# A change to a kernel

A Trainium2 kernel in raw Bass for eight cores. Each change is traced through the code before it is run; then its result is given, and at the end why.

## The inputs

From the reference program:

~~~python
kernel_name = 'mk_xattn_ffn_d2_seqx_r8_8f30dc'
~~~

The reference program's inputs, by name, type and shape, before any split over the cores:

~~~text
x: float32 [8, 128, 512]
ctx_4096: float32 [8, 128, 512]
mask_Bx1x4096_ff1: float32 [8, 1, 512]
mask_1x1xSxS2_ff0: float32 [1, 1, 128, 128]
L0_xattn_Wq: float32 [64, 128]
L0_xattn_bq: float32 [64]
L0_xattn_Wk: float32 [64, 128]
L0_xattn_bk: float32 [64]
L0_xattn_Wv: float32 [64, 128]
L0_xattn_bv: float32 [64]
L0_xattn_Wo: float32 [128, 64]
L0_xattn_bo: float32 [128]
L0_ffn_w_gate: float32 [1376, 512]
L0_ffn_w_up: float32 [1376, 512]
L0_ffn_w_down: float32 [512, 1376]
L1_xattn_Wq: float32 [4096, 512]
L1_xattn_Wk: float32 [1024, 512]
L1_xattn_Wv: float32 [1024, 512]
L1_xattn_Wo: float32 [512, 4096]
L1_xattn_q_norm_w: float32 [128]
L1_xattn_k_norm_w: float32 [128]
L1_ffn_w12: float32 [1024, 512]
L1_ffn_b12: float32 [1024]
L1_ffn_w3: float32 [512, 512]
L1_ffn_b3: float32 [512]
~~~

## The kernel

This version passes the check below. Parts that the changes do not touch are left out, as marked.

~~~python
from contextlib import ExitStack
import concourse.bass as bass
from concourse import mybir
F32 = mybir.dt.float32
FR = mybir.dt.float32r
ACT = mybir.ActivationFunctionType
ALU = mybir.AluOpType
AX_X = mybir.AxisListType.X
CORES = 8
P = 128
D = 512
KC = D // P
EPS = 1e-5
H0, DH0 = 8, 8
E0 = H0 * DH0
STACK = 32
NPATCH = D // P
MASKED = -1e30
# ... lines 19 to 22 left out
STREAM = (["k0", "k1", "v0", "g0", "u0", "g1", "u1", "d0", "g2", "u2", "d1", "d2", "v1", "q0", "q1"]
          + [n for g in range(2, KVH) for n in ([f"q{g}"] + [f"o{g - 3}"] * (g > 2))]
          + [f"o{g}" for g in range(KVH - 3, KVH)] + ["G", "U", "D"])
AT = {name: i for i, name in enumerate(STREAM)}
WHOLE = ("k0", "k1", "v0", "v1")
WIDTH = {"g2": LASTW, "u2": LASTW}
PARTS = {"d2": -(-LASTW // P)}
STAGES = 13
def used(name):
    return AT[name] + 1
def turned_parts(n):
    return n + 1 + (n >= NBLK - 1)
DOWN = ["d0", "d1", "d2"]
GATE = ["g0", "g1", "g2"]
UP = ["u0", "u1", "u2"]
# ... lines 38 to 43 stand in the diff
def build(nc, A, out):
    with ExitStack() as ctx:
        def alloc(stack):
            return lambda name, shape, dt=F32: stack.enter_context(nc.sbuf_tensor(name, shape, dt))
        ps = ctx.enter_context(nc.psum_tensor("ps", [P, 8, 512], F32))
        g_ = alloc(ctx)
        stage = g_("stage", [P, STAGES, KC, D])
        x = g_("x", [P, D])
        xn = g_("xn", [P, D])
        hT = g_("hT", [P, KC, P])
# ... lines 54 to 60 stand in the diff
        k_raw = g_("k_raw", [P, KVH, HD])
        k_norm = g_("k_norm", [P, KVH, HD])
        kT = g_("kT", [P, KVH, P])
        v = g_("v", [P, KVH, HD])
        ksum = g_("ksum", [P, KVH])
        kvar = g_("kvar", [P, KVH])
        krstd = g_("krstd", [P, KVH])
        norm_w = g_("norm_w", [P, 3])
        ones = g_("ones", [1, P])
        ones_r = g_("ones_r", [1, P], FR)
# ... lines 71 to 106 stand in the diff
            bias_in = a_("bias_in", [1, 3 * D])
            bias_hi = a_("bias_hi", [1, 3 * D], FR)
            bias_lo = a_("bias_lo", [1, 3 * D], FR)
            silu = a_("silu", [P, 2, D])
            gated = a_("gated", [P, 2, D])
            gT = a_("gT", [P, 2, KC, P])
# ... lines 113 to 116 left out
            qvar = a_("qvar", [P, GROUP])
            rq = a_("rq", [P, GROUP])
            prob = a_("prob", [P, 2, GROUP, P])
            negmax = a_("negmax", [P, 2, GROUP])
            den = a_("den", [P, 2, GROUP])
# ... lines 122 to 135 stand in the diff
            s_done masked_ready negmax_ready exp_ready rden_ready pn_ready p_turned pT_ready
            pv_done oT_ready
# ... lines 138 to 152 stand in the diff
            return AT[name] % STAGES
        def chunk_in(eng, name):
            eng.wait_ge(w_in[slot_of(name)], 16 * (AT[name] // STAGES + 1))
        block = ctx.enter_context(nc.Block())
# ... lines 157 to 165 stand in the diff
                if c >= STAGES:
                    sp.wait_ge(S["chunk_used"], c - STAGES + 1)
# ... lines 168 to 207 stand in the diff
            pool.wait_ge(S["kvar_ready"], 1)
            V.tensor_tensor(krstd[:], kvar[:], neghalf[:], ALU.pow).then_inc(S["krstd_ready"], 1)
            pool.wait_ge(S["krstd_ready"], 1)
            V.tensor_tensor(k_norm[:], k_raw[:], krstd[:].unsqueeze(2).broadcast_to([P, KVH, HD]), ALU.mult)\
             .then_inc(S["knorm_ready"], 1)
            ln_power(2)
            for s in range(STEPS):
# ... lines 215 to 217 left out
                if 1 <= s <= KVH:
                    g = s - 1
                    pool.wait_ge(S["rden_ready"], g + 1)
                    V.tensor_tensor(prob[:, g % 2], prob[:, g % 2],
                                    rden[:, g % 2].unsqueeze(2).broadcast_to([P, GROUP, P]), ALU.mult)\
                     .then_inc(S["pn_ready"], 1)
                if s in BIAS_STEPS:
                    i = BIAS_STEPS.index(s)
                    cols = slice(i * D, (i + 1) * D)
                    pool.wait_ge(S["bias_hi_ready"], i + 1)
                    V.tensor_tensor(bias_lo[:, cols], bias_in[:, cols], bias_hi[:, cols].bitcast(F32), ALU.subtract)\
                     .then_inc(S["bias_lo_ready"], 1)
            ln_power(3)
        @block.scalar
# ... lines 232 to 277 stand in the diff
                copy(hT[:], heads(LN_BANK)).then_inc(S["hT_ready"], 1)
            def gate(n, bank, w=D):
                act.wait_ge(S["chunk_used"], used(GATE[n]))
                wait(act, S["gated_ready"], n - 1)
                nc.scalar.activation(silu[:, n % 2, :w], ps[:, bank, :w], ACT.Silu).then_inc(S["silu_ready"], 1)
            def gated_evac(n, parts=KC, rows=P):
# ... lines 284 to 286 left out
                m = parts if rows == P else parts - 1
                last = copy(gT[:, n % 2, 0:m], heads(GT_BANK)[:, 0:m])
                if rows < P:
                    last.then_inc(S["gT_ready"], 1)
                    last = copy(gT[:rows, n % 2, m], heads(GT_BANK)[:rows, m])
                last.then_inc(S["gT_ready"], 1)
# ... lines 293 to 300 left out
            for n in range(2):
                act.wait_ge(S["kT_done"], n + 1)
                nc.scalar.activation(kT[:, 4 * n:4 * n + 4], heads(KT_BANKS[n]), ACT.Copy, scale=norm_w[:, 2:3])\
# ... lines 304 to 306 left out
            for s in range(STEPS):
                if 1 <= s <= KVH:
                    g = s - 1
                    act.wait_ge(S["q_turned"], g + 1)
                    wait(act, S["s_done"], g - 1)
                    copy(qT[:, g % 2], heads(QT_BANK)).then_inc(S["qT_ready"], 1)
                if s < KVH:
                    act.wait_ge(S["chunk_used"], used(f"q{s}"))
                    wait(act, S["qsum_ready"], s)
                    nc.scalar.activation(q_sq[:], heads(s % 2), ACT.Square).then_inc(S["sq_ready"], 1)
                if s in BIAS_STEPS:
                    i = BIAS_STEPS.index(s)
                    cols = slice(i * D, (i + 1) * D)
                    act.wait_ge(S["att_in"], 32)
                    copy(bias_hi[:, cols], bias_in[:, cols]).then_inc(S["bias_hi_ready"], 1)
                    if s == BIAS_STEPS[-1]:
                        copy(ones_r[:], ones[:]).then_inc(S["bias_hi_ready"], 1)
                if 1 <= s <= KVH:
                    act.wait_ge(S["negmax_ready"], g + 1)
                    for h in range(GROUP):
                        e = nc.scalar.activation(prob[:, g % 2, h], prob[:, g % 2, h], ACT.Exp,
                                                 bias=negmax[:, g % 2, h:h + 1], accum_out=den[:, g % 2, h:h + 1])
                    e.then_inc(S["exp_ready"], 1)
                if 2 <= s <= KVH + 1:
# ... lines 331 to 334 left out
                    copy(oT[:, g % 2], heads(OT_BANK)).then_inc(S["oT_ready"], 1)
            ln_evac(3)
            for j in range(2):
                act.wait_ge(*((S["half_done"], 1) if j == 0 else (S["chunk_used"], used("G"))))
                nc.scalar.activation(silu[:, j, :HALF], ps[:, j, :HALF], ACT.Silu).then_inc(S["silu_ready"], 1)
                act.wait_ge(S["g_turned"], NBLK + j + 1)
                copy(gT[:, 0, 2 * j:2 * j + 2], heads(G1T_BANKS[j])[:, 0:2]).then_inc(S["gT_ready"], 1)
# ... lines 342 to 421 stand in the diff
                wait(dve, S["g_turned"], n - 1)
                V.tensor_tensor(gated[:, n % 2, :w], ps[:, bank, :w], silu[:, n % 2, :w], ALU.mult)\
                 .then_inc(S["gated_ready"], 1)
# ... lines 425 to 431 stand in the diff
            dve.wait_ge(S["ksum_ready"], 1)
            V.tensor_scalar(kvar[:], ksum[:], 1.0 / HD, EPS, ALU.mult, ALU.add).then_inc(S["kvar_ready"], 1)
            gate_up(1, 3)
            gate_up(2, 1, LASTW)
            add_to_x(DOWN_BANK, "d2")
            layer_norm(2)
            dve.wait_ge(S["att_in"], 32)
            for s in range(STEPS):
                if 2 <= s <= KVH + 1:
                    g = s - 2
                    dve.wait_ge(S["p_turned"], g + 1)
                    wait(dve, S["pv_done"], g - 1)
                    V.tensor_copy(pT[:, g % 2], heads(PT_BANK)).then_inc(S["pT_ready"], 1)
                if s < KVH:
                    dve.wait_ge(S["sq_ready"], s + 1)
                    V.tensor_reduce(qsum[:], q_sq[:], AX_X, ALU.add).then_inc(S["qsum_ready"], 1)
                    dve.wait_ge(S["qsum_ready"], s + 1)
                    wait(dve, S["rq_ready"], s)
                    V.tensor_scalar(qvar[:], qsum[:], 1.0 / HD, EPS, ALU.mult, ALU.add).then_inc(S["qvar_ready"], 1)
                if 1 <= s <= KVH:
                    g = s - 1
                    dve.wait_ge(S["s_done"], g + 1)
                    wait(dve, S["p_turned"], g - 1)
                    V.tensor_tensor(prob[:, g % 2], heads(S_BANK), mask1[:].unsqueeze(1).broadcast_to([P, GROUP, P]),
                                    ALU.add).then_inc(S["masked_ready"], 1)
                    dve.wait_ge(S["masked_ready"], g + 1)
                    V.tensor_reduce(negmax[:, g % 2], prob[:, g % 2], AX_X, ALU.max, negate=True)\
                     .then_inc(S["negmax_ready"], 1)
                if s < KVH:
                    dve.wait_ge(S["rq_ready"], s + 1)
                    wait(dve, S["q_turned"], s - 1)
                    V.tensor_tensor(q_norm[:, s % 2], heads(s % 2), rq[:].unsqueeze(2).broadcast_to([P, GROUP, HD]),
                                    ALU.mult).then_inc(S["qnorm_ready"], 1)
                if 1 <= s <= KVH:
                    dve.wait_ge(S["exp_ready"], g + 1)
                    V.reciprocal(rden[:, g % 2], den[:, g % 2]).then_inc(S["rden_ready"], 1)
            add_to_x(WO_BANK, f"o{KVH - 1}")
            layer_norm(3)
            for j in range(2):
                dve.wait_ge(S["silu_ready"], NBLK + j + 1)
                dve.wait_ge(*((S["half_done"], 2) if j == 0 else (S["chunk_used"], used("U"))))
                V.tensor_tensor(gated[:, j, :HALF], ps[:, 2 + j, :HALF], silu[:, j, :HALF], ALU.mult)\
                 .then_inc(S["gated_ready"], 1)
            add_to_x(DOWN_BANK, "D")
# ... lines 476 to 485 stand in the diff
                cols = cols or slice(0, w)
                last = T.matmul(o, src, stage[:rows, slot_of(name), p, cols], start=start, stop=stop)
                if p == PARTS.get(name, KC) - 1 and cols.stop == w:
                    last.then_inc(S["chunk_used"], 1)
                return last
            def kv(name, p):
                i = WHOLE.index(name)
                if p == 0:
# ... lines 494 to 503 stand in the diff
                for k in range(n):
# ... lines 505 to 595 stand in the diff
            def project(name, bank, parts=range(KC), start=True):
                w = WIDTH.get(name, D)
                for k in parts:
                    part(name, k, ps[:, bank, :w], hT[:, k], start and k == 0, k == KC - 1)
            def turn_gated(n, w=D):
# ... lines 601 to 603 left out
                for k in range(-(-w // P)):
                    cols = min(P, w - k * P)
                    last = T.transpose(heads(GT_BANK)[:cols, k], gated[:, n % 2, k * P:k * P + cols], ident[:])
                last.then_inc(S["g_turned"], 1)
            def down(n, start, stop, w=D):
                pe.wait_ge(S["gT_ready"], turned_parts(n))
                parts = -(-w // P)
                for k in range(parts):
                    rows = min(P, w - k * P)
                    part(DOWN[n], k, ps[:, DOWN_BANK], gT[:rows, n % 2, k],
                         start and k == 0, stop and k == parts - 1)
            ln_turn(1)
            kv("v0", 3)
# ... lines 617 to 620 left out
            pe.wait_ge(S["v_copied"], 1)
# ... lines 622 to 630 left out
            for n in range(2):
                turn(KT_BANKS[n], lambda h: k_norm[:, 4 * n + h]).then_inc(S["kT_done"], 1)
            down(2, False, True, LASTW)
            for p in range(3):
                kv("v1", p)
            pe.wait_ge(S["kT_copied"], 2)
            ln_turn(2)
            kv("v1", 3)
            ln_wait(2)
            for s in range(STEPS):
                def output(parts):
                    for h in parts:
                        part(f"o{s - 3}", h, ps[:, WO_BANK], oT[:, (s - 3) % 2, h],
                             s == 3 and h == 0, s == STEPS - 1 and h == GROUP - 1)
                if s < KVH:
                    project(f"q{s}", s % 2, range(KC if s == 1 else 2))
                if 1 <= s <= KVH:
                    g = s - 1
                    pe.wait_ge(S["qnorm_ready"], g + 1)
                    wait(pe, S["qT_ready"], g)
                    turn(QT_BANK, lambda h: q_norm[:, g % 2, h]).then_inc(S["q_turned"], 1)
                if s < KVH and s != 1:
                    project(f"q{s}", s % 2, range(2, KC))
                if 2 <= s <= KVH + 1:
                    g = s - 2
                    pe.wait_ge(S["pn_ready"], g + 1)
                    wait(pe, S["pT_ready"], g)
                    turn(PT_BANK, lambda h: prob[:, g % 2, h]).then_inc(S["p_turned"], 1)
                if s == STEPS - 1:
                    pe.wait_ge(S["bias_hi_ready"], 4)
                    pe.wait_ge(S["bias_lo_ready"], 3)
                    for bank, cols in ((0, slice(0, HALF)), (1, slice(HALF, D)), (2, slice(D, D + HALF)),
                                       (3, slice(D + HALF, 2 * D)), (DOWN_BANK, slice(2 * D, 3 * D))):
                        o = ps[:, bank, :cols.stop - cols.start]
                        T.matmul(o, ones_r[:], bias_hi[:, cols], start=True, stop=False)
                        T.matmul(o, ones_r[:], bias_lo[:, cols], start=False, stop=False)
# ... lines 667 to 670 left out
                if 1 <= s <= KVH:
                    g = s - 1
                    pe.wait_ge(S["qT_ready"], g + 1)
                    wait(pe, S["masked_ready"], g)
                    for h in range(GROUP):
                        last = T.matmul(heads(S_BANK)[:, h], qT[:, g % 2, h], kT[:, g], start=True, stop=True)
                    last.then_inc(S["s_done"], 1)
                if 3 <= s <= KVH:
                    output(range(2))
                if 2 <= s <= KVH + 1:
                    g = s - 2
                    if g == 0:
                        pe.wait_ge(S["v_copied"], 2)
                    pe.wait_ge(S["pT_ready"], g + 1)
                    wait(pe, S["oT_ready"], g)
                    T.matmul(ps[:, OT_BANK], v[:, g], pT[:, g % 2].rearrange("p h n -> p (h n)"), start=True, stop=True)\
# ... lines 687 to 691 left out
            def half_project(name, bank, j):
                for k in range(KC):
                    last = part(name, k, ps[:, bank, :HALF], hT[:, k], False, k == KC - 1,
                                slice(j * HALF, (j + 1) * HALF))
                if j == 0:
                    last.then_inc(S["half_done"], 1)
            def half_turn(j):
                pe.wait_ge(S["gated_ready"], NBLK + j + 1)
                for k in range(2):
                    last = T.transpose(heads(G1T_BANKS[j])[:, k], gated[:, j, k * P:(k + 1) * P], ident[:])
                last.then_inc(S["g_turned"], 1)
            def half_down(j):
                pe.wait_ge(S["gT_ready"], turned_parts(NBLK - 1) + j + 1)
                for k in range(2 * j, 2 * j + 2):
                    part("D", k, ps[:, DOWN_BANK], gT[:, 0, k], False, k == KC - 1)
# ... lines 707 to 714 left out
def kernel(**inputs):
# ... lines 716 to 719 left out
    def stack(w, group, parts):
        o = np.zeros((P,) + w.shape[1:], w.dtype)
        for h in range(4):
            for r in range(parts):
                at = STACK * h + DH0 * r
                o[at:at + DH0] = w[(4 * group + h) * DH0:(4 * group + h + 1) * DH0]
        return o
    wst = np.zeros((P, 4, P), np.float32)
    stack_col = np.zeros((P, 6), np.float32)
    mask_sel = np.zeros((1, P), np.float32)
    for grp in range(2):
        wst[:, 2 * grp] = stack(a["L0_xattn_Wk"], grp, 3).T
        wst[:, 2 * grp + 1] = stack(a["L0_xattn_Wq"], grp, 3).T
        stack_col[:, 2 * grp] = stack(a["L0_xattn_bk"], grp, 3)
        stack_col[:, 2 * grp + 1] = stack(a["L0_xattn_bq"], grp, 3)
        stack_col[3 * DH0::STACK, 2 * grp + 1] = 1.0
    for h in range(4):
        stack_col[STACK * h + DH0:STACK * h + 2 * DH0, 4] = -1.0
        stack_col[STACK * h + 2 * DH0:STACK * h + 3 * DH0, 5] = -1.0
    mask_sel[0, 3 * DH0::STACK] = 1.0
    wo0 = np.zeros((P, 2, P), np.float32)
# ... lines 741 to 776 left out
    for b in range(CORES):
        ctx = a["ctx_4096"][b]
# ... lines 779 to 786 left out
    A = {n[3:]: nc.dram_tensor(n, v.shape, mybir.dt.from_np(v.dtype), kind="ExternalInput").ap()
# ... lines 788 to 792 left out
~~~

## The check

Each version is built for the chip and then run in the instruction-level simulator with its race detector on. The run must end, and the outputs must be finite and agree with the reference within bounds. A version can fail by a data race, a semaphore race, a deadlock, NaN or inf, wrong values, a read of memory that it has not written, or a refusal by the build. The simulator fills memory that was never written with NaN and refuses most reads of bytes that still belong to an earlier tile. The race detector takes semaphore waits and drains, with what follows from them, as order. Queue order serves between TensorE's matmuls and transposes, except in the row-tile case below; on another engine it does not order a compute instruction's write after an earlier compute instruction's read, whatever the distance. It also counts as data races, when nothing orders them, two engines on one PSUM bank and 32-partition quadrant, reads included; two matmuls from different row tiles of one tiling mode into one bank and quadrant; and two Pool instructions in which different Q7 cores both read or both write the same 16 partitions, the cores being counted from each operand's start partition. A wait on an engine's compute instruction covers its earlier compute instructions. Most reads of SBUF or PSUM bytes last written under another tensor's name are refused, padding included.

## Change 1, to the kernel above

~~~diff
--- before.py
+++ after.py
@@ -38,6 +38,7 @@
 HALF = D // 2
 BIAS_STEPS = (3, 4, 5)
 STEPS = KVH + 3
+FILL = 12
 def wait(eng, sem, value):
     if value > 0:
         eng.wait_ge(sem, value)
@@ -54,7 +55,7 @@
         ctxT = g_("ctxT", [P, KC, P])
         ident = g_("ident", [P, P])
         neghalf = g_("neghalf", [P, KVH])
-        stats = g_("stats", [P, 6])
+        stats = g_("stats", [P, 2, 6])
         meanvar = g_("meanvar", [P, 2])
         vareps = g_("vareps", [P, 1])
         rstd = g_("rstd", [P, 1])
@@ -71,36 +72,30 @@
         with ExitStack() as l0:
             a_ = alloc(l0)
             ctx_nat = a_("ctx_nat", [P, D])
-            wst_in = a_("wst_in", [P, 4, P])
-            wst_hi = a_("wst_hi", [P, 4, P], FR)
-            wst_lo = a_("wst_lo", [P, 4, P], FR)
-            stack_col = a_("stack_col", [P, 10])
+            wst = a_("wst", [P, 4, P])
+            stack_col = a_("stack_col", [P, 6])
+            q_sel = a_("q_sel", [P, 1])
+            q_bias = a_("q_bias", [P, 2])
             wv0 = a_("wv0", [P, E0])
             bv0 = a_("bv0", [P, E0])
-            mask_sel_in = a_("mask_sel_in", [1, P])
-            mask_sel = a_("mask_sel", [1, P], FR)
+            sel_rows = a_("sel_rows", [2, P + 1])
             mask_row = a_("mask_row", [1, D])
             mask_step = a_("mask_step", [1, D])
-            mask_bias = a_("mask_bias", [1, D], FR)
-            xn0_hi = a_("xn0_hi", [P, D], FR)
-            xn0_lo = a_("xn0_lo", [P, D], FR)
-            q_stack = a_("q_stack", [P, 2, D], FR)
-            k_stack = a_("k_stack", [P, 2, D], FR)
+            key_rows = a_("key_rows", [2, D])
+            q_stack = a_("q_stack", [P, 2, D])
+            k_stack = a_("k_stack", [P, 2, D])
             v_aug = a_("v_aug", [P, NPATCH, H0, DH0 + 1])
-            smax0 = a_("smax0", [P, 4, 8])
-            work0 = a_("work0", [P, 2, 4, 4, P])
-            pT0 = a_("pT0", [P, 4, 4, P])
-            neg_hi = pT0[:].rearrange("p h s n -> p h (s n)").bitcast(FR)
+            neg_pad = a_("neg_pad", [P, 2, 4, P])
+            pT0 = a_("pT0", [P, 4, 2, 4, P])
             rden0 = a_("rden0", [P, NPATCH, H0])
             o_tile = a_("o_tile", [P, NPATCH, E0])
             gel = a_("gel", [P, 2, P])
-            gel_hi = a_("gel_hi", [P, 2, P], FR)
-            gel_lo = a_("gel_lo", [P, 2, P], FR)
-            wo0_in = a_("wo0_in", [P, 2, P])
-            wo0_hi = a_("wo0_hi", [P, 2, P], FR)
-            wo0_lo = a_("wo0_lo", [P, 2, P], FR)
+            gel_masked = a_("gel_masked", [P, 2, P])
+            wo0 = a_("wo0", [P, 2, P])
             bo0 = a_("bo0", [P, 1])
+            mask_g = a_("mask_g", [P, 2, P])
             mask_b = a_("mask_b", [P, D])
+            zeros = a_("zeros", [P, D], mybir.dt.bfloat16)
         with ExitStack() as l1:
             a_ = alloc(l1)
             mask1 = a_("mask1", [P, P])
@@ -122,14 +117,14 @@
             rden = a_("rden", [P, 2, GROUP])
             pT = a_("pT", [P, 2, GROUP, P])
             oT = a_("oT", [P, 2, GROUP, P])
-        names = """x_in early_in ctxT_in ctx_in mask_in late_in att_in out_written
-            ident_zero ident_ready const_ready
+        names = """x_in wst_in early_in ctxT_in ctx_in value_in late_in att_in out_written
+            ident_zero ident_ready const_ready zeros_ready
             chunk_used
             ln_step ln_rstd xn_ready ln_turned hT_ready
-            col_ready wst_hi_ready wst_lo_ready factor_ready maskb_ready xh_ready xl_ready
-            stack_done neghi_ready stack_ready v0_done v0_ready vaug_ready
-            s0_done max0_ready sub0_ready exp0_ready t0_done t0_ready t0_last_ready pv0_done rden0_ready o0_ready
-            oT0_done gelu_ready gelhi_ready gello_ready wo0_hi_ready wo0_lo_ready wo0_done delta0_ready x_ready
+            sel_zero key_zero wst_ready q_sel_ready q_bias_ready mask_step_ready mask_ready factor_ready
+            k_stack_done q_stack_done k_stack_ready q_stack_ready v0_done v0_ready vaug_ready neg_zero
+            s0_done max0_ready max_done max_ready st0_done exp0_ready pv0_done rden0_ready o0_ready
+            oT0_done gelu_ready gel_ready wo0_done bo_ready xb_ready half0_ready stats_ready x_ready
             k_copied v_copied ksq_ready ksum_ready kvar_ready krstd_ready knorm_ready kT_done kT_copied
             half_done silu_ready gated_ready g_turned gT_ready
             sq_ready qsum_ready qvar_ready rq_ready qnorm_ready q_turned qT_ready
@@ -138,15 +133,19 @@
             bias_hi_ready bias_lo_ready""".split()
         S = {n: ctx.enter_context(nc.semaphore(n)) for n in names}
         w_in = [ctx.enter_context(nc.semaphore(f"w_in{i}")) for i in range(STAGES)]
-        STACKS = ((1, 6), (0, 7), (2, 5), (3, 4))
-        T0_BANK = 4
-        KV_BANK, PV0_BANK, WO0_BANK, OT0_BANK = 6, 7, 4, 5
-        LN_BANK, GT_BANK, DOWN_BANK = 5, 6, 7
+        K0_BANK, Q0_BANK = 4, 6
+        ST_BANKS = 4, 0, 2, 4
+        V0_BANK, PV0_BANK, WO0_BANK, OT0_BANKS = 3, 7, 2, (0, 1)
+        KV_BANKS = 6, 5, 6, 6
+        LN_BANK, GT_BANK, DOWN_BANK = 4, 6, 7
         KT_BANKS = 4, 5
         G1T_BANKS = 6, 4
         QT_BANK, S_BANK, PT_BANK, OT_BANK, WO_BANK = 2, 3, 4, 5, 6
-        scores0 = ps[:, 0:4, :].rearrange("p a (s n) -> p a s n", s=4)
         pv0 = ps[:, PV0_BANK, 0:4 * H0 * (DH0 + 1)].rearrange("p (a h e) -> p a h e", a=NPATCH, h=H0)
+        def pair_cols(q):
+            return slice(2 * P * q, 2 * P * (q + 1))
+        def tiles(bank):
+            return ps[:, bank:bank + 2, :].rearrange("p a (s n) -> p a s n", n=P)
         def heads(bank, n=GROUP):
             return ps[:, bank].rearrange("p (h d) -> p h d", h=n)
         def slot_of(name):
@@ -157,9 +156,12 @@
         @block.sync
         def _(sp):
             sp.dma_start(x[:], A["x"]).then_inc(S["x_in"], 16)
-            for dst, src in ((wst_in[:], A["wst"]), (stack_col[:, 0:6], A["stack_col"]),
-                             (mask_sel_in[:], A["mask_sel"]), (mask_row[:], A["mask"])):
-                sp.dma_start(dst, src).then_inc(S["early_in"], 16)
+            sp.dma_start(wst[:], A["wst"]).then_inc(S["wst_in"], 16)
+            sp.dma_start(stack_col[:], A["stack_col"]).then_inc(S["early_in"], 16)
+            sp.dma_start(mask_row[:], A["mask"]).then_inc(S["early_in"], 16)
+            sp.wait_ge(S["sel_zero"], 1)
+            sp.dma_start(sel_rows[0:1, 0:P], A["mask_sel"]).then_inc(S["early_in"], 16)
+            sp.dma_start(sel_rows[1:2, 1:P + 1], A["mask_sel"]).then_inc(S["early_in"], 16)
             sp.dma_start(ctxT[:], A["ctxT"]).then_inc(S["ctxT_in"], 16)
             def chunk_load(c):
                 name = STREAM[c]
@@ -168,40 +170,49 @@
                 n, w = PARTS.get(name, KC), WIDTH.get(name, D)
                 sp.dma_start(stage[:, slot_of(name), 0:n, :w], A["weights"][c, :, 0:n, :w])\
                   .then_inc(w_in[slot_of(name)], 16)
-            chunk_load(0)
-            sp.dma_start(ctx_nat[:], A["ctx"]).then_inc(S["ctx_in"], 16)
-            for dst, src in ((wv0[:], A["wv0"]), (bv0[:], A["bv0"].partition_broadcast(P)), (wo0_in[:], A["wo0"]),
-                             (bo0[:], A["bo0"]), (norm_w[:, 0:2], A["norm_w"]),
-                             (mask_b[:], A["mask"].rearrange("a s -> (a s)").partition_broadcast(P))):
-                sp.dma_start(dst, src).then_inc(S["late_in"], 16)
-            for c in range(1, STAGES):
+            for c in range(STAGES):
                 chunk_load(c)
             for c in range(STAGES, len(STREAM)):
                 if STREAM[c] == "q0":
-                    sp.wait_ge(S["x_ready"], 1)
+                    sp.wait_ge(S["half0_ready"], 2)
                     sp.dma_start(mask1[:], A["mask1"]).then_inc(S["att_in"], 16)
                     sp.dma_start(bias_in[:], A["bias"]).then_inc(S["att_in"], 16)
                 chunk_load(c)
-            sp.wait_ge(S["x_ready"], 4)
+            sp.wait_ge(S["x_ready"], 3)
             sp.dma_start(out, x[:]).then_inc(S["out_written"], 16)
             sp.wait_ge(S["out_written"], 16)
         @block.gpsimd
         def _(pool):
             V = nc.gpsimd
             V.memset(neghalf[:], -0.5).then_inc(S["const_ready"], 1)
+            V.memset(sel_rows[:], 0.0).then_inc(S["sel_zero"], 1)
+            V.memset(zeros[:], 0.0).then_inc(S["zeros_ready"], 1)
             V.memset(ident[:], 0.0).then_inc(S["ident_zero"], 1)
             V.memset(ones[:], 1.0).then_inc(S["const_ready"], 1)
             V.memset(v_aug[:], 1.0).then_inc(S["vaug_ready"], 1)
             pool.wait_ge(S["ident_zero"], 1)
             V.affine_select(out=ident[:], in_=ident[:], compare_op=ALU.not_equal, fill=1.0, base=0,
                             pattern=[[-1, P]], channel_multiplier=1).then_inc(S["ident_ready"], 1)
+            V.memset(key_rows[:], 1.0).then_inc(S["key_zero"], 1)
             def ln_power(i):
-                pool.wait_ge(S["ln_step"], 3 * i + 3)
+                pool.wait_ge(S["ln_step"], 2 * i + 2)
                 V.tensor_tensor(rstd[:], vareps[:], neghalf[:, 0:1], ALU.pow).then_inc(S["ln_rstd"], 1)
             pool.wait_ge(S["const_ready"], 2)
+            pool.wait_ge(S["wst_in"], 16)
+            V.memset(wst[:].rearrange("p m (h c) -> p m h c", c=STACK)[:, 1::2, :, DH0:3 * DH0], 0.0)\
+             .then_inc(S["wst_ready"], 1)
             ln_power(0)
-            pool.wait_ge(S["wo0_hi_ready"], 1)
-            V.tensor_tensor(wo0_lo[:], wo0_in[:], wo0_hi[:].bitcast(F32), ALU.subtract).then_inc(S["wo0_lo_ready"], 1)
+            pool.wait_ge(S["early_in"], 16 * 4)
+            pool.wait_ge(S["key_zero"], 1)
+            V.tensor_scalar(mask_step[:], mask_row[:], 0.0, -MASKED, ALU.is_gt, ALU.mult).then_inc(S["mask_step_ready"], 1)
+            pool.wait_ge(S["mask_step_ready"], 1)
+            V.tensor_scalar(key_rows[0:1, :], mask_step[:], MASKED, None, ALU.add).then_inc(S["mask_ready"], 1)
+            V.memset(neg_pad[:], 0.0).then_inc(S["neg_zero"], 1)
+            pool.wait_ge(S["late_in"], 16 * 6)
+            V.tensor_scalar(mask_b[:], mask_b[:], bo0[:], None, ALU.mult).then_inc(S["bo_ready"], 1)
+            pool.wait_ge(S["bo_ready"], 1)
+            pool.wait_ge(S["xn_ready"], 2)
+            V.tensor_tensor(x[:], x[:], mask_b[:], ALU.add).then_inc(S["xb_ready"], 1)
             ln_power(1)
             pool.wait_ge(S["k_copied"], 2)
             V.tensor_tensor(k_norm[:], k_raw[:], k_raw[:], ALU.mult).then_inc(S["ksq_ready"], 1)
@@ -232,46 +243,45 @@
         def _(act):
             def copy(o, i):
                 return nc.scalar.activation(o, i, ACT.Copy)
-            act.wait_ge(S["early_in"], 16 * 4)
-            copy(wst_hi[:], wst_in[:]).then_inc(S["wst_hi_ready"], 1)
-            copy(mask_sel[:], mask_sel_in[:]).then_inc(S["wst_hi_ready"], 1)
-            act.wait_ge(S["xn_ready"], 1)
-            copy(xn0_hi[:], xn[:]).then_inc(S["xh_ready"], 1)
-            act.wait_ge(S["col_ready"], 1)
-            for i, (m, bank) in enumerate(STACKS):
-                act.wait_ge(S["stack_done"], i + 1)
-                nc.scalar.activation(neg_hi[:, m], ps[:, bank], ACT.Identity, bias=stack_col[:, 6 + m:7 + m],
-                                     scale=stack_col[:, 4 + m % 2:5 + m % 2]).then_inc(S["neghi_ready"], 1)
+            act.dma_start(ctx_nat[:], A["ctx"]).then_inc(S["ctx_in"], 16)
+            act.dma_start(wv0[:], A["wv0"]).then_inc(S["ctx_in"], 16)
+            act.dma_start(bv0[:], A["bv0"].partition_broadcast(P)).then_inc(S["value_in"], 16)
+            mask_pairs = A["mask"].rearrange("o (q a n) -> o a q n", q=2, a=2)
+            for dst, src in ((mask_b[:], A["mask"].rearrange("a s -> (a s)").partition_broadcast(P)),
+                             (bo0[:], A["bo0"]), (wo0[:], A["wo0"]), (norm_w[:, 0:2], A["norm_w"]),
+                             (mask_g[0:E0], mask_pairs[0, 0].partition_broadcast(E0)),
+                             (mask_g[E0:P], mask_pairs[0, 1].partition_broadcast(E0))):
+                act.dma_start(dst, src).then_inc(S["late_in"], 16)
+            def q_evac(q):
+                for g in range(2):
+                    nc.scalar.activation(q_stack[:, g, pair_cols(q)], ps[:, Q0_BANK + g, pair_cols(q)], ACT.Identity,
+                                         bias=q_bias[:, g:g + 1]).then_inc(S["q_stack_ready"], 1)
             def kv_copy(i):
                 act.wait_ge(S["chunk_used"], used(WHOLE[i]))
                 dst = (k_raw, v)[i // 2][:, 4 * (i % 2):4 * (i % 2) + 4]
-                copy(dst, heads(KV_BANK)).then_inc(S[("k_copied", "v_copied")[i // 2]], 1)
+                copy(dst, heads(KV_BANKS[i])).then_inc(S[("k_copied", "v_copied")[i // 2]], 1)
             def exp0(u):
-                q, half = divmod(u, 2)
-                act.wait_ge(S["sub0_ready"], u + 1)
-                w = work0[:, q, 2 * half:2 * half + 2]
-                nc.scalar.activation(w, w, ACT.Exp, scale=float(DH0) ** -0.5).then_inc(S["exp0_ready"], 1)
-            def evac_t0(u):
-                q, half = divmod(u, 2)
-                for j in range(2):
-                    act.wait_ge(S["t0_done"], 2 * u + j + 1)
-                    wait(act, S["pv0_done"], 4 * (q - 1) + 2 * half + j + 1)
-                    copy(pT0[:, 2 * half + j], heads(T0_BANK + j)).then_inc(S["t0_ready"], 1)
-            act.wait_ge(S["late_in"], 16 * 6)
-            copy(wo0_hi[:], wo0_in[:]).then_inc(S["wo0_hi_ready"], 1)
+                act.wait_ge(S["st0_done"], u + 1)
+                nc.scalar.activation(pT0[:, u], tiles(ST_BANKS[u]), ACT.Exp, scale=float(DH0) ** -0.5)\
+                  .then_inc(S["exp0_ready"], 1)
+            def gelu0(q):
+                act.wait_ge(S["oT0_done"], q + 1)
+                nc.scalar.activation(gel[:, q], ps[:, OT0_BANKS[q], 0:P], ACT.Gelu).then_inc(S["gelu_ready"], 1)
+            act.wait_ge(S["q_bias_ready"], 1)
+            for q in range(2):
+                act.wait_ge(S["q_stack_done"], q + 1)
+                q_evac(q)
+            act.wait_ge(S["max_done"], 1)
+            q_evac(0)
             exp0(0)
-            evac_t0(0)
+            act.wait_ge(S["max_done"], 2)
+            q_evac(1)
             exp0(1)
             exp0(2)
-            evac_t0(1)
+            exp0(3)
+            gelu0(0)
             kv_copy(0)
-            exp0(3)
-            evac_t0(2)
-            act.wait_ge(S["oT0_done"], 1)
-            nc.scalar.activation(gel[:], ps[:, OT0_BANK, 0:2 * P].rearrange("p (s n) -> p s n", s=2), ACT.Gelu)\
-              .then_inc(S["gelu_ready"], 1)
-            act.wait_ge(S["gelu_ready"], 1)
-            copy(gel_hi[:], gel[:]).then_inc(S["gelhi_ready"], 1)
+            gelu0(1)
             kv_copy(1)
             def ln_evac(i):
                 act.wait_ge(S["ln_turned"], i)
@@ -342,80 +352,82 @@
         @block.vector
         def _(dve):
             V = nc.vector
-            def layer_norm(i, between=lambda: None):
-                wait(dve, S["x_ready"], i)
-                V.bn_stats(stats[:], x[:]).then_inc(S["ln_step"], 1)
-                dve.wait_ge(S["ln_step"], 3 * i + 1)
+            def stats_of(i, half):
+                n = D // 2
+                V.bn_stats(stats[:, half], x[:, half * n:(half + 1) * n]).then_inc(S["stats_ready"], 1)
+            def normalize(i, halves=1):
+                dve.wait_ge(S["stats_ready"], 2 * i + 2)
                 V.bn_aggr(meanvar[:], stats[:]).then_inc(S["ln_step"], 1)
-                dve.wait_ge(S["ln_step"], 3 * i + 2)
+                dve.wait_ge(S["ln_step"], 2 * i + 1)
                 V.tensor_scalar(vareps[:], meanvar[:, 1:2], EPS, None, ALU.add).then_inc(S["ln_step"], 1)
-                between()
                 dve.wait_ge(S["ln_rstd"], i + 1)
-                V.tensor_scalar(xn[:], x[:], meanvar[:, 0:1], rstd[:], ALU.subtract, ALU.mult).then_inc(S["xn_ready"], 1)
+                for q in range(2):
+                    V.tensor_scalar(xn[:, pair_cols(q)], x[:, pair_cols(q)], meanvar[:, 0:1], rstd[:],
+                                    ALU.subtract, ALU.mult).then_inc(S["xn_ready"], 1)
+            def layer_norm(i):
+                dve.wait_ge(S["x_ready"], i - 1)
+                for half in range(2):
+                    stats_of(i, half)
+                normalize(i)
             dve.wait_ge(S["x_in"], 16)
-            def early():
-                dve.wait_ge(S["early_in"], 16 * 4)
-                V.tensor_tensor(stack_col[:, 6:10].rearrange("p (a b) -> p a b", b=2),
-                                stack_col[:, 0:4].rearrange("p (a b) -> p a b", b=2),
-                                stack_col[:, 4:6].unsqueeze(1).broadcast_to([P, 2, 2]), ALU.mult)\
-                 .then_inc(S["col_ready"], 1)
-                dve.wait_ge(S["wst_hi_ready"], 1)
-                V.tensor_tensor(wst_lo[:], wst_in[:], wst_hi[:].bitcast(F32), ALU.subtract)\
-                 .then_inc(S["wst_lo_ready"], 1)
-            layer_norm(0, early)
-            V.tensor_scalar(mask_step[:], mask_row[:], 0.0, -MASKED, ALU.is_gt, ALU.mult).then_inc(S["maskb_ready"], 1)
-            dve.wait_ge(S["xh_ready"], 1)
-            V.tensor_tensor(xn0_lo[:], xn[:], xn0_hi[:].bitcast(F32), ALU.subtract).then_inc(S["xl_ready"], 1)
-            dve.wait_ge(S["maskb_ready"], 1)
-            V.tensor_scalar(mask_bias[:], mask_step[:], MASKED, None, ALU.add).then_inc(S["maskb_ready"], 1)
-            for i, (m, bank) in enumerate(STACKS):
-                dve.wait_ge(S["neghi_ready"], i + 1)
-                V.scalar_tensor_tensor((k_stack, q_stack)[m % 2][:, m // 2], ps[:, bank], stack_col[:, m:m + 1],
-                                       pT0[:, m].rearrange("p s n -> p (s n)"), ALU.add, ALU.add).then_inc(S["stack_ready"], 1)
-            def soft0(u):
+            for half in range(2):
+                stats_of(0, half)
+            normalize(0)
+            dve.wait_ge(S["early_in"], 16 * 4)
+            V.scalar_tensor_tensor(q_sel[:], stack_col[:, 4:5], 1.0, stack_col[:, 5:6], ALU.add, ALU.add)\
+             .then_inc(S["q_sel_ready"], 1)
+            dve.wait_ge(S["q_sel_ready"], 1)
+            V.tensor_scalar(q_bias[:], stack_col[:, 1:4:2], q_sel[:], None, ALU.mult).then_inc(S["q_bias_ready"], 1)
+            def k_evac(q):
+                dve.wait_ge(S["k_stack_done"], q + 1)
+                V.tensor_tensor(k_stack[:, :, pair_cols(q)], ps[:, K0_BANK:K0_BANK + 2, pair_cols(q)],
+                                stack_col[:, 0:4:2].unsqueeze(2).broadcast_to([P, 2, 2 * P]), ALU.add)\
+                 .then_inc(S["k_stack_ready"], 1)
+            def max0(u):
                 q, half = divmod(u, 2)
-                s = ps[:, 2 * half:2 * half + 2].rearrange("p a (s n) -> p (a s) n", n=P)
                 dve.wait_ge(S["s0_done"], u + 1)
-                V.tensor_reduce(smax0[:, u], s, AX_X, ALU.max).then_inc(S["max0_ready"], 1)
-                dve.wait_ge(S["max0_ready"], u + 1)
-                V.tensor_tensor(work0[:, q, 2 * half:2 * half + 2].rearrange("p a s n -> p (a s) n"), s,
-                                smax0[:, u].unsqueeze(2).broadcast_to([P, 8, P]), ALU.subtract)\
-                 .then_inc(S["sub0_ready"], 1)
-            def evac_t0(u):
-                q, half = divmod(u, 2)
-                for j in range(2):
-                    dve.wait_ge(S["t0_done"], 2 * u + j + 1)
-                    wait(dve, S["pv0_done"], 4 * (q - 1) + 2 * half + j + 1)
-                    V.tensor_copy(pT0[:, 2 * half + j], heads(T0_BANK + j)).then_inc(S["t0_last_ready"], 1)
-            def out0():
-                dve.wait_ge(S["pv0_done"], 8)
-                V.reciprocal(rden0[:].unsqueeze(3), pv0[:, :, :, DH0:DH0 + 1]).then_inc(S["rden0_ready"], 1)
-                dve.wait_ge(S["rden0_ready"], 1)
-                V.tensor_tensor(o_tile[:].rearrange("p s (h e) -> p s h e", e=DH0), pv0[:, :, :, 0:DH0],
-                                rden0[:].unsqueeze(3).broadcast_to([P, NPATCH, H0, DH0]), ALU.mult)\
+                V.tensor_reduce(neg_pad[:, q].rearrange("p s (h c) -> p h s c", c=STACK)
+                                [:, 2 * half:2 * half + 2, :, 3 * DH0 + 1],
+                                tiles(2 * half), AX_X, ALU.max, negate=True).then_inc(S["max0_ready"], 1)
+            def out0(q):
+                dve.wait_ge(S["pv0_done"], q + 1)
+                both = slice(2 * q, 2 * q + 2)
+                V.reciprocal(rden0[:, both].unsqueeze(3), pv0[:, both, :, DH0:DH0 + 1]).then_inc(S["rden0_ready"], 1)
+                dve.wait_ge(S["rden0_ready"], q + 1)
+                V.tensor_tensor(o_tile[:, both].rearrange("p s (h e) -> p s h e", e=DH0), pv0[:, both, :, 0:DH0],
+                                rden0[:, both].unsqueeze(3).broadcast_to([P, 2, H0, DH0]), ALU.mult)\
                  .then_inc(S["o0_ready"], 1)
-            soft0(0)
-            dve.wait_ge(S["late_in"], 16 * 6)
+            def mask_gel(q):
+                dve.wait_ge(S["gelu_ready"], q + 1)
+                V.tensor_tensor(gel_masked[:, q], gel[:, q], mask_g[:, q], ALU.mult).then_inc(S["gel_ready"], 1)
+            def add0(q):
+                dve.wait_ge(S["wo0_done"], q + 1)
+                V.tensor_tensor(x[:, pair_cols(q)], ps[:, WO0_BANK, pair_cols(q)], x[:, pair_cols(q)], ALU.add)\
+                 .then_inc(S["half0_ready"], 1)
+                dve.wait_ge(S["half0_ready"], q + 1)
+                stats_of(1, q)
             dve.wait_ge(S["vaug_ready"], 1)
+            dve.wait_ge(S["value_in"], 16)
             dve.wait_ge(S["v0_done"], 1)
             V.tensor_tensor(v_aug[:, :, :, 0:DH0],
-                            ps[:, 5, 0:NPATCH * E0].rearrange("p (s h e) -> p s h e", s=NPATCH, h=H0),
+                            ps[:, V0_BANK, 0:NPATCH * E0].rearrange("p (s h e) -> p s h e", s=NPATCH, h=H0),
                             bv0[:].rearrange("p (h e) -> p h e", e=DH0).unsqueeze(1).broadcast_to([P, NPATCH, H0, DH0]),
                             ALU.add).then_inc(S["v0_ready"], 1)
-            soft0(1)
-            soft0(2)
-            soft0(3)
-            evac_t0(3)
-            out0()
+            k_evac(0)
+            k_evac(1)
+            dve.wait_ge(S["neg_zero"], 1)
+            for u in range(4):
+                max0(u)
+            dve.wait_ge(S["late_in"], 16 * 6)
             V.tensor_scalar(norm_w[:, 2:3], norm_w[:, 0:1], norm_w[:, 1:2], float(HD) ** -0.5,
                             ALU.mult, ALU.mult).then_inc(S["factor_ready"], 1)
-            dve.wait_ge(S["gelhi_ready"], 1)
-            V.tensor_tensor(gel_lo[:], gel[:], gel_hi[:].bitcast(F32), ALU.subtract).then_inc(S["gello_ready"], 1)
-            dve.wait_ge(S["wo0_done"], 1)
-            V.scalar_tensor_tensor(mask_b[:], ps[:, WO0_BANK], bo0[:], mask_b[:], ALU.add, ALU.mult)\
-             .then_inc(S["delta0_ready"], 1)
-            dve.wait_ge(S["delta0_ready"], 1)
-            V.tensor_tensor(x[:], x[:], mask_b[:], ALU.add).then_inc(S["x_ready"], 1)
+            dve.wait_ge(S["xb_ready"], 1)
+            out0(0)
+            mask_gel(0)
+            out0(1)
+            add0(0)
+            mask_gel(1)
+            add0(1)
             def gate_up(n, bank, w=D):
                 dve.wait_ge(S["silu_ready"], n + 1)
                 dve.wait_ge(S["chunk_used"], used(UP[n]))
@@ -425,7 +437,7 @@
             def add_to_x(bank, last):
                 dve.wait_ge(S["chunk_used"], used(last))
                 V.tensor_tensor(x[:], x[:], ps[:, bank], ALU.add).then_inc(S["x_ready"], 1)
-            layer_norm(1)
+            normalize(1)
             gate_up(0, 1)
             dve.wait_ge(S["ksq_ready"], 1)
             V.tensor_reduce(ksum[:], k_norm[:], AX_X, ALU.add).then_inc(S["ksum_ready"], 1)
@@ -476,10 +488,6 @@
         @block.tensor
         def _(pe):
             T = nc.tensor
-            def three(o, s_hi, s_lo, m_hi, m_lo, start, stop):
-                T.matmul(o, s_hi, m_hi, start=start, stop=False)
-                T.matmul(o, s_hi, m_lo, start=False, stop=False)
-                return T.matmul(o, s_lo, m_hi, start=False, stop=stop)
             def part(name, p, o, src, start, stop, cols=None):
                 chunk_in(pe, name)
                 w, rows = WIDTH.get(name, D), src.shape[0]
@@ -494,10 +502,12 @@
                     chunk_in(pe, name)
                     if i == 0:
                         pe.wait_ge(S["ctxT_in"], 16)
-                        pe.wait_ge(S["stack_ready"], 1)
+                        pe.wait_ge(S["q_stack_ready"], 8)
+                    elif i == 1:
+                        pe.wait_ge(S["exp0_ready"], 4)
                     else:
-                        pe.wait_ge(S[("k_copied", "v_copied")[(i - 1) // 2]], (i - 1) % 2 + 1)
-                last = T.matmul(ps[:, KV_BANK], ctxT[:, p], stage[:, slot_of(name), p], start=p == 0, stop=p == KC - 1)
+                        pe.wait_ge(S[("k_copied", "v_copied")[(i - 2) // 1]], 1)
+                last = T.matmul(ps[:, KV_BANKS[i]], ctxT[:, p], stage[:, slot_of(name), p], start=p == 0, stop=p == KC - 1)
                 if p == KC - 1:
                     last.then_inc(S["chunk_used"], 1)
             def turn(bank, src, n=KC, w=P):
@@ -505,91 +515,119 @@
                     last = T.transpose(heads(bank)[:, k], src(k), ident[:])
                 return last
             pe.wait_ge(S["ident_ready"], 1)
-            pe.wait_ge(S["wst_hi_ready"], 2)
-            pe.wait_ge(S["wst_lo_ready"], 1)
-            pe.wait_ge(S["xh_ready"], 1)
-            pe.wait_ge(S["xl_ready"], 1)
-            for i, (m, bank) in enumerate(STACKS):
-                last = three(ps[:, bank], wst_hi[:, m], wst_lo[:, m], xn0_hi[:], xn0_lo[:], True, m % 2 == 1)
-                if m % 2 == 0:
-                    pe.wait_ge(S["maskb_ready"], 2)
-                    last = T.matmul(ps[:, bank], mask_sel[:], mask_bias[:], start=False, stop=True)
-                last.then_inc(S["stack_done"], 1)
-            def values():
-                pe.wait_ge(S["ctx_in"], 16)
-                pe.wait_ge(S["late_in"], 16 * 6)
-                pe.wait_ge(S["stack_ready"], 3)
-                for s in range(NPATCH):
-                    last = T.matmul(ps[:, 5, s * E0:(s + 1) * E0], ctx_nat[:, s * P:(s + 1) * P], wv0[:],
-                                    start=True, stop=True)
-                last.then_inc(S["v0_done"], 1)
+            pe.wait_ge(S["zeros_ready"], 1)
+            for _ in range(FILL):
+                T.matmul(ps[:, 0], zeros[:, 0:P], zeros[:], start=True, stop=True)
+            pe.wait_ge(S["ctx_in"], 32)
+            for s in range(NPATCH):
+                last = T.matmul(ps[:, V0_BANK, s * E0:(s + 1) * E0], ctx_nat[:, s * P:(s + 1) * P], wv0[:],
+                                start=True, stop=True)
+            last.then_inc(S["v0_done"], 1)
+            def stacks(q):
+                if q == 0:
+                    pe.wait_ge(S["wst_ready"], 1)
+                pe.wait_ge(S["xn_ready"], q + 1)
+                cols = pair_cols(q)
+                for g in range(2):
+                    T.matmul(ps[:, K0_BANK + g, cols], wst[:, 2 * g], xn[:, cols], start=True, stop=False)
+                for g in range(2):
+                    last = T.matmul(ps[:, Q0_BANK + g, cols], wst[:, 2 * g + 1], xn[:, cols], start=True, stop=True)
+                last.then_inc(S["q_stack_done"], 1)
+                pe.wait_ge(S["mask_ready"], 1)
+                for g in range(2):
+                    last = T.matmul(ps[:, K0_BANK + g, cols], sel_rows[:, 0:P], key_rows[:, cols], start=False, stop=True)
+                last.then_inc(S["k_stack_done"], 1)
+            def score_tiles(bank, u, turned):
+                q, half = divmod(u, 2)
+                for s in range(4):
+                    grp, patch = s // 2, 2 * q + s % 2
+                    for a in range(2):
+                        h = 2 * half + a
+                        rows = slice(STACK * h, STACK * h + STACK)
+                        cols = slice(patch * P, patch * P + P)
+                        qs, ks = q_stack[rows, grp, cols], k_stack[rows, grp, cols]
+                        last = T.matmul(tiles(bank)[:, a, s], ks if turned else qs, qs if turned else ks,
+                                        start=True, stop=True)
+                return last
             def scores(u):
                 q, half = divmod(u, 2)
-                wait(pe, S["sub0_ready"], u - 1)
+                pe.wait_ge(S["k_stack_ready"], q + 1)
+                pe.wait_ge(S["q_stack_ready"], 2 * q + 2)
+                if u == 1:
+                    pe.wait_ge(S["v0_ready"], 1)
+                if u >= 2:
+                    pe.wait_ge(S["max0_ready"], u - 1)
+                score_tiles(2 * half, u, False).then_inc(S["s0_done"], 1)
+            def add_max(q):
+                pe.wait_ge(S["max0_ready"], 2 * q + 2)
                 for s in range(4):
                     grp, patch = s // 2, 2 * q + s % 2
-                    for h in range(2 * half, 2 * half + 2):
-                        rows = slice(STACK * h, STACK * h + STACK)
-                        cols = slice(patch * P, patch * P + P)
-                        last = T.matmul(scores0[:, h, s], q_stack[rows, grp, cols], k_stack[rows, grp, cols],
-                                        start=True, stop=True)
-                last.then_inc(S["s0_done"], 1)
-            def turn_p0(u):
+                    last = T.matmul(ps[:, Q0_BANK + grp, patch * P:(patch + 1) * P], neg_pad[:, q, s], ident[:],
+                                    start=False, stop=True, skip_group_check=True)
+                last.then_inc(S["max_done"], 1)
+            def scores_turned(u):
+                q, half = divmod(u, 2)
+                pe.wait_ge(S["q_stack_ready"], 4 + 2 * q + 2)
+                if u == 0:
+                    pe.wait_ge(S["k_stack_ready"], 2)
+                elif u < 3:
+                    pe.wait_ge(S["max0_ready"], u + 2)
+                else:
+                    pe.wait_ge(S["exp0_ready"], 1)
+                score_tiles(ST_BANKS[u], u, True).then_inc(S["st0_done"], 1)
+            def times_v0(u):
                 q, half = divmod(u, 2)
                 pe.wait_ge(S["exp0_ready"], u + 1)
-                if u == 0:
-                    pe.wait_ge(S["stack_ready"], 4)
-                    pe.wait_ge(S["v0_ready"], 1)
-                for j in range(2):
-                    wait(pe, S["t0_ready"], 2 * u - 1 + j)
-                    turn(T0_BANK + j, lambda s: work0[:, q, 2 * half + j, s]).then_inc(S["t0_done"], 1)
-            def times_v0(u):
-                q, half = divmod(u, 2)
-                for j in range(2):
-                    pe.wait_ge(*((S["t0_last_ready"], j + 1) if u == 3 else (S["t0_ready"], 2 * u + j + 1)))
-                    h = 2 * half + j
+                for a in range(2):
                     for s in range(4):
-                        last = T.matmul(pv0[:, 2 * q + s % 2, 4 * (s // 2) + h], pT0[:, h, s],
-                                        v_aug[:, 2 * q + s % 2, 4 * (s // 2) + h], start=True, stop=True)
+                        patch, head = 2 * q + s % 2, 4 * (s // 2) + 2 * half + a
+                        last = T.matmul(pv0[:, patch, head], pT0[:, u, a, s], v_aug[:, patch, head],
+                                        start=True, stop=True)
+                if half == 1:
                     last.then_inc(S["pv0_done"], 1)
-            kv("k0", 0)
-            pe.wait_ge(S["stack_ready"], 4)
+            def turn_o0(q):
+                pe.wait_ge(S["o0_ready"], q + 1)
+                T.transpose(ps[:, OT0_BANKS[q], 0:P], o_tile[:, 2 * q:2 * q + 2].rearrange("p a e -> p (a e)"), ident[:])\
+                 .then_inc(S["oT0_done"], 1)
+            def out_patches(q):
+                pe.wait_ge(S["gel_ready"], q + 1)
+                for a in range(2):
+                    last = T.matmul(ps[:, WO0_BANK, (2 * q + a) * P:(2 * q + a + 1) * P], wo0[:, a], gel_masked[:, q],
+                                    start=True, stop=True)
+                last.then_inc(S["wo0_done"], 1)
+            stacks(0)
+            stacks(1)
             scores(0)
             scores(1)
-            values()
+            scores(2)
+            add_max(0)
+            scores(3)
+            scores_turned(0)
+            scores_turned(1)
+            add_max(1)
+            times_v0(0)
+            scores_turned(2)
+            times_v0(1)
+            scores_turned(3)
+            kv("k0", 0)
+            times_v0(2)
+            turn_o0(0)
             kv("k0", 1)
-            scores(2)
-            turn_p0(0)
+            times_v0(3)
+            pe.wait_ge(S["late_in"], 16 * 6)
             kv("k0", 2)
-            times_v0(0)
-            scores(3)
-            turn_p0(1)
+            out_patches(0)
             kv("k0", 3)
-            times_v0(1)
-            turn_p0(2)
+            turn_o0(1)
             kv("k1", 0)
-            turn_p0(3)
-            times_v0(2)
-            times_v0(3)
             kv("k1", 1)
-            pe.wait_ge(S["t0_last_ready"], 2)
-            pe.wait_ge(S["o0_ready"], 1)
-            for q in range(2):
-                last = T.transpose(ps[:, OT0_BANK, q * P:(q + 1) * P],
-                                   o_tile[:, 2 * q:2 * q + 2].rearrange("p a e -> p (a e)"), ident[:])
-            last.then_inc(S["oT0_done"], 1)
+            out_patches(1)
             kv("k1", 2)
             kv("k1", 3)
-            pe.wait_ge(S["gello_ready"], 1)
-            pe.wait_ge(S["wo0_lo_ready"], 1)
-            out_patches = ps[:, WO0_BANK].rearrange("p (s a n) -> p a s n", s=2, a=2)
-            for a in range(2):
-                last = three(out_patches[:, a], wo0_hi[:, a], wo0_lo[:, a], gel_hi[:], gel_lo[:], True, True)
-            last.then_inc(S["wo0_done"], 1)
             for p in range(3):
                 kv("v0", p)
             def ln_turn(i):
-                pe.wait_ge(S["xn_ready"], i + 1)
+                pe.wait_ge(S["xn_ready"], 2 * i + 2)
                 turn(LN_BANK, lambda k: xn[:, k * P:(k + 1) * P]).then_inc(S["ln_turned"], 1)
             def ln_wait(i):
                 pe.wait_ge(S["hT_ready"], i)
~~~

### Trace

1. Hunks in diff order.
 - `FILL = 12`; `stats` becomes [P, 2, 6].
 - Layer-0 buffers: the hi/lo splits, `work0` and `smax0` go; `wst`, `q_sel`, `q_bias`, `sel_rows`, `key_rows`, `neg_pad`, `mask_g`, `gel_masked` and `zeros` come; `pT0` doubles.
 - Semaphores are renamed.
 - Banks: K0 4-5, Q0 6-7, score tiles 0-3, ST 4/0/2/4, V0 3, PV0 7, WO0 2, OT0 0 and 1, KV 6/5/6/6, LN 4.
 - Sync: early loads, `sel_rows`, plain weight order.
 - Pool: memsets, mask rows, `x += mask_b`.
 - Scalar: late DMAs, `q_evac`, `exp0`, `gelu0`.
 - Vector: halved layer norm, `k_evac`, `max0`, `out0(q)`, `add0`.
 - Tensor: filler, `stacks(q)`, scores, `add_max`, turned scores, `times_v0`, kv waits.

2. Space. `work0` (16,384 bytes per partition) leaves. `pT0` grows by 8,192 and `neg_pad` adds 4,096. The hi/lo copies of `wst`, `xn0`, `wo0` and `gel` also go. No shortage arises here.

3. Early inputs. `early_in` gets `stack_col`, `mask_row` and two `sel_rows` rows: 4 × 16 = 64, equal to `wait_ge(S["early_in"], 16 * 4)`. The `sel_rows` DMAs wait for `sel_zero`, so the memset precedes them. `key_rows` is set to 1.0, then row 0 is rewritten after `wait_ge(S["key_zero"], 1)`; `mask_ready` follows, and `stacks` waits for it. The Pool memset of `wst` follows `wst_in` 16, and PE waits for `wst_ready`. All bytes are written under these names before their first read.

4. Layer-norm counts. Each normalize adds 2 to `ln_step`; `ln_power(i)` waits 2i+2. `xn_ready` gets 2 per norm; `ln_turn(i)` waits 2i+2. `stats_ready` gets 2 per norm. For i=1 the two come from `add0`. `layer_norm(2)` waits `x_ready` 1, given by `add_to_x(DOWN_BANK, "d2")`, and the final sync wait of 3 matches d2, o and D. The counts agree.

5. Row tiles. `score_tiles` writes head h = 2·half + a into bank + a. u=0: heads 0,1 in banks 0,1. u=1: heads 2,3 in banks 2,3. u=2: banks 0,1 after `max0_ready` 1. Turned u=1 puts heads 2,3 in banks 0,1 where heads 0,1 wrote, but waits `max0_ready` 3, which needs `s0_done` 3. Turned u=2 waits 4; turned u=3 waits `exp0_ready` 1, which needs `st0_done` 1. Different row tiles never meet in a bank unordered.

6. `stacks(q)` against its evacuation. PE, q=0: matmuls into banks 4,5 columns 0:256, then banks 6,7 columns 0:256, the last raising `q_stack_done` to 1; then the mask matmuls raise `k_stack_done` to 1. PE goes straight to `stacks(1)`, whose waits are `wait_ge(S["xn_ready"], 2)` and `mask_ready`. It then writes `ps[:, K0_BANK + g, 256:512]` and `ps[:, Q0_BANK + g, 256:512]`: the same four banks, all partitions.

7. Question: is `q_evac(0)` ordered against that? ScalarE runs `wait_ge(S["q_bias_ready"], 1)`, `wait_ge(S["q_stack_done"], 1)`, then reads `ps[:, Q0_BANK + g, 0:256]`. For the read to come first, PE would need a wait on `q_stack_ready`; its first is in `scores(0)` (`2 * q + 2`, value 2), after `stacks(1)`. For the read to come later, ScalarE would need `q_stack_done` 2; it asks for 1. `q_bias_ready` comes from VectorE after `normalize(0)` and depends on no second-stack matmul. Neither direction is ordered. Columns differ, but the Trainium skill's PSUM page says a collision is by bank × 32-partition quadrant, disjoint columns included, and the check counts it as a data race.

8. The same for `k_evac(0)`. VectorE waits `k_stack_done` 1 and reads banks 4,5 columns 0:256; `stacks(1)` writes columns 256:512 of them, again with no wait between. VectorE's earlier `v0_done` wait concerns matmuls before `stacks(0)`. This is a second unordered pair.

9. `pv0`, bank 7. `times_v0(1)` raises `pv0_done` to 1; `out0(0)` waits for 1 and reads bank 7 patches 0,1. `times_v0(2)` waits only `exp0_ready` 3 and writes bank 7 patches 2,3. ScalarE's `exp0(2)` does not wait for `out0(0)`. PE's `turn_o0(0)` wait on `o0_ready` stands after `times_v0(2)`. Unordered too.

10. Where the halves are ordered. `out_patches(1)` waits `gel_ready` 2; `mask_gel(1)` follows `add0(0)` on VectorE, so the bank 2 read is covered. `add_max(0)` follows `scores(2)`, whose wait is `q_stack_ready` 4, so the first `q_evac` reads are done. `add_max(1)` follows `scores_turned(0)`, which waits 6, covering the second `q_evac(0)`.

11. Accumulation in `add_max`. In `stacks`, both halves of Q0 use `start=True`. The Trainium skill's PSUM page says a first matmul clears the written bits of the whole 2 KiB bank on the quadrants it touches. So `stacks(1)` clears the bits of columns 0:256. `add_max(0)` then writes patches 0 and 1 with `start=False`: bits clear, so it overwrites the query sums instead of adding. `q_evac(0)` copies back bias and the negated maximum only; the turned scores of patches 0,1 lose Wq·x. Patches 2,3 keep their bits set by `stacks(1)`: the `add_max(0)` matmuls carry no start flag and clear nothing, so `add_max(1)` adds properly. That makes wrong values, visible at the output comparison.

12. KV banks. k0 in bank 6 waits `q_stack_ready` 8, so every Q0 read is over. k1 in bank 5 waits `exp0_ready` 4, after the last ST read. v0 waits `k_copied` 1, which drains bank 6; v1 waits `v_copied` 1. LN bank 4 comes after k1's wait. `OT0_BANKS` 0 and 1 were last read by `exp0(1)`, covered by `times_v0(1)`. These close. The Trainium skill does not say what `skip_group_check` does.

13. Weighing. Nothing on the printed lines points to a build refusal or cycle. Two faults stand. The unordered bank sharing between TensorE and its readers is met first, at `stacks(1)` against `q_evac(0)` and `k_evac(0)`, and is repeated at `out0(0)`. The lost accumulation in `add_max(0)` is certain, but appears only when outputs are compared. The forecast is a data race on a PSUM bank.

Verdict before the run: it fails with a data race (chance of passing: 4 in 100).

### Result

The version failed with a data race.

~~~text
PsumBankConflict: PSUM bank conflict (core 0): Activation READ(ps) and the earlier PE WRITE(ps) both use PSUM bank 6, partitions 0-31, and nothing orders them: the earlier instruction is PE instruction #25 and engine Activation is only synchronized with PE instructions through #20.
Prior Instruction I-667 :  PE Matmult out=[dt.float32@ps_set+3328:[[4096, 128], [1, 256]]] in=[dt.float32@xn_set+256:[[512, 128], [1, 256]], dt.float32@wst_set+128:[[512, 128], [1, 128]]] start_tensor_calc=True stop_tensor_calc=True tile_size=(128, 128) tile_position=(0, 0) 
Current Instruction I-209 : ACT Activation wait:S[q_stack_done]>=1 out=[dt.float32@q_stack_set:[[1024, 128], [1, 256]]] in=[dt.float32@ps_set+3072:[[4096, 128], [1, 256]], dt.float32@q_bias_set:[[2, 128], [1, 1]], 1, 0] func=ActivationFunctionType.Identity  update:S[q_stack_ready]++1
~~~

## Trying a fix

Step 7 found it: PE #25 is the first query matmul of `stacks(1)`, bank 6; the Activation read is `q_evac(0)`, covered only through #20. Steps 8, 9 and 11 name the sibling faults mended too. Evacuation must follow both halves; one full-width query matmul also preserves the written bits.

~~~diff
--- before.py
+++ after.py
@@ -270,5 +270,5 @@
             act.wait_ge(S["q_bias_ready"], 1)
             for q in range(2):
-                act.wait_ge(S["q_stack_done"], q + 1)
+                act.wait_ge(S["q_stack_done"], 1)
                 q_evac(q)
             act.wait_ge(S["max_done"], 1)
@@ -380,5 +380,5 @@
             V.tensor_scalar(q_bias[:], stack_col[:, 1:4:2], q_sel[:], None, ALU.mult).then_inc(S["q_bias_ready"], 1)
             def k_evac(q):
-                dve.wait_ge(S["k_stack_done"], q + 1)
+                dve.wait_ge(S["k_stack_done"], 2)
                 V.tensor_tensor(k_stack[:, :, pair_cols(q)], ps[:, K0_BANK:K0_BANK + 2, pair_cols(q)],
                                 stack_col[:, 0:4:2].unsqueeze(2).broadcast_to([P, 2, 2 * P]), ALU.add)\
@@ -531,7 +531,8 @@
                 for g in range(2):
                     T.matmul(ps[:, K0_BANK + g, cols], wst[:, 2 * g], xn[:, cols], start=True, stop=False)
-                for g in range(2):
-                    last = T.matmul(ps[:, Q0_BANK + g, cols], wst[:, 2 * g + 1], xn[:, cols], start=True, stop=True)
-                last.then_inc(S["q_stack_done"], 1)
+                if q == 1:
+                    for g in range(2):
+                        last = T.matmul(ps[:, Q0_BANK + g], wst[:, 2 * g + 1], xn[:], start=True, stop=True)
+                    last.then_inc(S["q_stack_done"], 1)
                 pe.wait_ge(S["mask_ready"], 1)
                 for g in range(2):
@@ -606,4 +607,5 @@
             scores_turned(1)
             add_max(1)
+            pe.wait_ge(S["q_stack_ready"], 8)
             times_v0(0)
             scores_turned(2)
@@ -611,6 +613,6 @@
             scores_turned(3)
             kv("k0", 0)
+            turn_o0(0)
             times_v0(2)
-            turn_o0(0)
             kv("k0", 1)
             times_v0(3)
~~~

Both stack readers now follow all stack writes, and `add_max` finds its bits set. `turn_o0(0)` before `times_v0(2)` protects `out0(0)`. A hidden conflict is closed as well: the second `q_evac(1)` reads bank 7 while `times_v0(0)` may write it, so PE waits for `q_stack_ready` 8. `add_max(1)` precedes that wait and `o0_ready` 1 needs only `times_v0(1)`, so no cycle forms. Left-out bank uses and numerical bounds are the remaining risk. Chance of passing: 84 in 100.

The patched version passed the check.

The run confirms that the patched version passes; it was not run on a chip. The patch cures the reported fault. It gives up part of the column pipelining: `q_evac(0)` and `k_evac(0)` now wait for both halves, and TensorE waits for `out0(0)` before `times_v0(2)`. No run tested alone the key wait, the full-width query matmul, the moved `turn_o0(0)` or the wait for `q_stack_ready` 8.

## Why change 1 failed

By the check and the PSUM page of the Trainium skill, one engine at a time may use a bank × quadrant, disjoint columns included. Before the change each of the four `STACKS` entries had a bank of its own, and `out0` waited for `pv0_done` 8, after the last write of `pv0`.

By that page a chip is harmed when the accesses coincide: `PSUM_COLLISION` and mostly wrong data for the reader.

The trace in hindsight. Steps 6 and 7 decided the verdict, and they hold. The runs do not separate steps 8, 9 and 11, but the patched version has none of the three: `k_evac(0)` waits for `k_stack_done` 2, `turn_o0(0)` stands before `times_v0(2)`, and one `start=True` query matmul fills each bank, so `add_max(0)` adds.

The trace missed one pair. `times_v0(0)` writes bank 7 after `exp0_ready` 1, while the second `q_evac(1)`, queued behind `exp0(0)`, may still read that bank. The patched version waits for `q_stack_ready` 8 there.

To carry over. When a pass is split into column halves, list for each PSUM bank which engine still reads the first half while TensorE writes the second, since disjoint columns do not separate them. Check also that a second `start=True` in the bank does not clear the written bits that a later `start=False` matmul needs.
